# A change to a kernel

A Trainium2 kernel in raw Bass. Each change is traced through the code before it is run; then its result is given, and at the end why.

## The inputs

The reference program's inputs, by name, type and shape:

~~~text
x: float32 [16, 128, 128]
ctx_1024: float32 [16, 128, 128]
L0_xattn_igate_w: float32 [8, 384]
L0_xattn_igate_b: float32 [8]
L0_xattn_fgate_w: float32 [8, 384]
L0_xattn_fgate_b: float32 [8]
L0_xattn_ln_scale: float32 [128]
L0_ffn_k0: bool [256, 512]
L0_ffn_k1: bool [512, 512]
L0_ffn_k2: bool [512, 128]
L0_ffn_s0: float32 []
L0_ffn_s1: float32 []
L0_ffn_s2: float32 []
~~~

## The kernel

This version passes the check below. Parts that the changes do not touch are left out, as marked.

~~~python
from contextlib import ExitStack
import concourse.bass as bass
# ... lines 3 to 8 stand in the diff
B, S, D = 16, 128, 128
NH = 8
DH = D // NH
GB = 4
NG = B // GB
FG = 2
NF = B // FG
FFN_LAG = 5
SLOTS = B + FFN_LAG + 2
# ... lines 18 to 23 stand in the diff
ONE = DH
TOK = FG * S
XR = 3 * GB
# ... lines 27 to 43 stand in the diff
    return tuple([(i, m) for i, m in part if 0 <= i < NF] for part in (early, late))
SUMS = [at for n in range(SLOTS) for part in ffn_of_slot(n) for at in part]
HIDDEN_SUMS = [at for at in SUMS if at[1] < LAST]
def sums_to(f, m):
    return SUMS.index((f, m)) + 1
def hidden_to(f, m):
    return HIDDEN_SUMS.index((f, m)) + 1
def xattn_ffn(nc, x, ctx_in, igate_w, igate_b, fgate_w, fgate_b, ln_scale, k0, k1, k2, s0, s1, s2, running_max, out):
    with ExitStack() as stack:
        def sb(name, shape, dt=F32):
            return stack.enter_context(nc.sbuf_tensor(name, shape, dt))
        def ps(name, shape, dt=F32):
            return stack.enter_context(nc.psum_tensor(name, shape, dt))
        def sem(name):
            return stack.enter_context(nc.semaphore(name))
        ident = sb("ident", [128, 128])
        ident16 = sb("ident16", [128, 128], F16)
        gate_rows = sb("gate_rows", [2 * NH, 3 * D])
        wq = sb("wq", [128, 2, VW])
        wkv = sb("wkv", [128, 2, VW])
# ... lines 64 to 70 stand in the diff
        k0_in = sb("k0_in", [128, 2, F], U8)
        k1_in = sb("k1_in", [128, FT, F], U8)
        k2_in = sb("k2_in", [128, FT, D], U8)
        w0_half = sb("w0_half", [128, 2, F], F16)
        w0 = sb("w0", [128, F], F16)
        w1 = sb("w1", [128, FT, F], F16)
        w2 = sb("w2", [128, FT, D], F16)
        xs = sb("xs", [128, B, D])
        cs_in = sb("cs_in", [128, B, D])
        vals = sb("vals", [128, 2, GB, NH, VW])
        xn = sb("xn", [128, 2 * GB, D])
        st_q = sb("st_q", [128, GB, 6])
        mv_q = sb("mv_q", [128, GB, 2])
        ve_q = sb("ve_q", [128, GB])
        rs_q = sb("rs_q", [128, GB])
        qcT = sb("qcT", [128, 2, GB, 2, S])
        q_heads = sb("q_heads", [128, 2, GB, NH // 2, S])
        f_min = sb("f_min", [128, S])
        f_abs = sb("f_abs", [128, S])
        f_exp = sb("f_exp", [128, S])
# ... lines 91 to 97 stand in the diff
        maxb = sb("maxb", [128, 2, GB, NH, S])
        dmat = sb("dmat", [128, 2, NH, S])
        cmat = sb("cmat", [128, 2, NH, S])
        oT = sb("oT", [128, 2, 2, S])
        den = sb("den", [128, 2, NH])
        hatt = sb("hatt", [128, 2, D])
        st_h = sb("st_h", [128, 2, 6])
# ... lines 105 to 113 left out
        x2 = sb("x2", [128, 2, D])
        x2p = sb("x2p", [128, 2, 2, D], F16)
        x2T = sb("x2T", [128, 2, 2, TOK], F16)
        h1 = sb("h1", [128, FT, 2, TOK], F16)
        h2 = sb("h2", [128, FT, 2, TOK], F16)
        outb = sb("outb", [128, 2, FG, D])
# ... lines 120 to 126 stand in the diff
        gatew_loaded = sem("gatew_loaded")
        ffnw_loaded = sem("ffnw_loaded")
        ffns_loaded = sem("ffns_loaded")
        lns_loaded = sem("lns_loaded")
        ident_ready = sem("ident_ready")
        consts_ready = sem("consts_ready")
        q_heads_cleared = [sem(f"q_heads_cleared{p}") for p in range(2)]
# ... lines 134 to 138 left out
        w1_ready = sem("w1_ready")
        q_stats = sem("q_stats")
        q_rstd = sem("q_rstd")
        xn_ready = sem("xn_ready")
        vals_ready = sem("vals_ready")
        turned = sem("turned")
        turned_out = sem("turned_out")
        gates_ready = sem("gates_ready")
# ... lines 147 to 165 stand in the diff
        o_turned = sem("o_turned")
        o_read = sem("o_read")
        h_stats = sem("h_stats")
        h_centre = sem("h_centre")
        h_rstd = sem("h_rstd")
        x_stats = sem("x_stats")
# ... lines 172 to 177 left out
        x2T_ready = sem("x2T_ready")
# ... lines 179 to 181 left out
        out_ready = sem("out_ready")
        out_stored = [sem(f"out_stored{p}") for p in range(2)]
        dve_own = sem("dve_own")
        act_own = sem("act_own")
        pool_own = sem("pool_own")
        def group_rows(dram, g):
# ... lines 188 to 200 stand in the diff
                         outb[:, f % 2]).then_inc(out_stored[f % 2], 16)
        block = stack.enter_context(nc.Block())
        @block.sync
        def _(sp):
            def load_x(g):
                sp.dma_start(xs[:, GB * g:GB * (g + 1)], group_rows(x, g)).then_inc(x_loaded[g], 16)
            def load_ctx(g):
                sp.dma_start(cs_in[:, GB * g:GB * (g + 1)], group_rows(ctx_in, g)).then_inc(ctx_loaded[g], 16)
            load_x(0)
            for n, bias in enumerate((igate_b, fgate_b)):
                sp.dma_start(bias_in[:, n:n + 1], bias.rearrange("(h a) -> h a", a=1)).then_inc(gatew_loaded, 16)
            load_x(1)
            load_ctx(1)
            for k_dram, k_in in ((k0, k0_in), (k1, k1_in), (k2, k2_in)):
                sp.dma_start(k_in[:, :, :], k_dram.rearrange("(c p) n -> p c n", p=128)).then_inc(ffnw_loaded, 16)
            load_x(2)
            load_x(3)
            def spread_heads(g):
                sp.wait_ge(q_heads_cleared[g % 2], 1)
# ... lines 220 to 243 stand in the diff
                sp.wait_ge(out_stored[p], 16 * (NF // 2))
        @block.tensor
        def _(pe):
# ... lines 247 to 259 stand in the diff
                    pe.wait_ge(gatew_ready, 1)
                pe.wait_ge(turned_out, 2 * (g + 1))
                for n in range(2):
                    for part, w in enumerate((wq, wkv)):
                        for j in range(GB):
# ... lines 265 to 284 stand in the diff
                    if n >= 1:
                        pe.wait_ge(c_ready, 2 * (n - 1) + half + 1)
                    rows = slice(64 * half, 64 * (half + 1))
                    pe.matmul(pS[:, 4 * half:4 * half + 4].rearrange("p h s -> p (h s)"), qcT[rows, g % 2, j, 1],
                              q_heads[rows, g % 2, j].rearrange("p h s -> p (h s)"),
                              start=True, stop=True).then_inc(scores_ready, 1)
            def weigh(n):
                pe.wait_ge(vals_ready, n + 1)
                if n >= 1:
                    pe.wait_ge(o_read, n)
                for half in range(2):
                    pe.wait_ge(c_ready, 2 * n + half + 1)
                    for i in range(4):
                        h = 4 * half + i
                        last = pe.matmul(pO[32 * i:32 * i + VW, half], vals[:, n // GB % 2, n % GB, h],
                                         cmat[:, n % 2, h], start=True, stop=True)
                last.then_inc(pv_ready, 1)
            def turn_o(n):
                pe.wait_ge(oT_ready, n + 1)
                for half in range(2):
                    last = pe.transpose(pO[:, 2 + half], oT[:, n % 2, half], ident[:, :])
                last.then_inc(o_turned, 1)
            def turn_x2(n):
                f, j = divmod(n, FG)
                if j == 0 and f >= 2:
                    pe.wait_ge(x2T_ready, f - 1)
# ... lines 311 to 317 stand in the diff
                if at >= FB:
                    f_before, m_before = SUMS[at - FB]
                    if m_before == LAST:
                        pe.wait_ge(out_ready, f_before + 1)
                    else:
                        pe.wait_ge(ffn_low, hidden_to(f_before, m_before))
                bank = ffn_place(f, m)
                if m == LAST:
                    for j in range(FG):
                        for k in range(FT):
                            if j == 0 and k % FU == 0:
                                pe.wait_ge(ffn_low, hidden_to(f, LAST // 2 + k // FU))
                            for part in range(2):
                                last = pe.matmul(bank[:, 0, D * j:D * (j + 1)], h2[:, k, part, S * j:S * (j + 1)],
                                                 w2[:, k], start=(k == 0 and part == 0),
                                                 stop=(k == FT - 1 and part == 1))
                    last.then_inc(ffn_sums, 1)
                    return
                for u in range(FU):
                    tile = (FU * m + u) % FT
                    columns = slice(128 * tile, 128 * (tile + 1))
                    if m < LAST // 2:
                        if m == 0:
                            pe.wait_ge(w02_ready, 1)
                            pe.wait_ge(x2T_ready, f + 1)
                        for part in range(2):
# ... lines 344 to 350 stand in the diff
                            for part in range(2):
                                last = pe.matmul(bank[:, u], w1[:, k, columns], h1[:, k, part],
                                                 start=(k == 0 and part == 0), stop=(k == FT - 1 and part == 1))
                last.then_inc(ffn_sums, 1)
            def keep_busy(products):
                for _ in range(products):
                    pe.matmul(pF[FB - 1][:, 0, 0:128], ident[:, :], ident[:, :], start=True, stop=True)
            pe.wait_ge(ident_ready, 1)
            keep_busy(8)
            pe.wait_ge(consts_ready, 1)
            pe.wait_ge(gatew_loaded, 16 * 4)
            for part in range(3):
                last = pe.transpose(pF[0][0:D, 0, 2 * NH * part:2 * NH * (part + 1)], gate_rows[:, D * part:D * (part + 1)],
                                    ident[0:2 * NH, 0:2 * NH])
            for j in range(GB):
                last = pe.matmul(pF[0][32 * j:32 * j + VW, 0, 6 * NH:6 * NH + 2], ident[0:NH, 0:VW], bias_in[:, :], start=True, stop=True)
            last.then_inc(gatew_turned, 1)
            turn(0, 1)
            keep_busy(2)
# ... lines 370 to 385 stand in the diff
                early, late = ffn_of_slot(n)
                if prepare and k == 0 and n > 0:
# ... lines 388 to 399 stand in the diff
                    turn(g + 2, 0)
                for f, m in early:
                    ffn(f, m)
                if 0 <= n - 1 < B:
                    turn_o(n - 1)
                for f, m in late:
                    ffn(f, m)
        @block.scalar
        def _(act):
            own = [0]
            def step(ins):
                own[0] += 1
                ins.then_inc(act_own, 1)
                act.wait_ge(act_own, own[0])
            def turn_out(g, part):
# ... lines 415 to 438 stand in the diff
                act.activation(em_row(g), em_row(g), ACT.Copy, bias=EPS).then_inc(am_ready, 1)
            def decay(n, heads):
# ... lines 441 to 456 stand in the diff
            def take_o(n):
                act.wait_ge(pv_ready, n + 1)
                if n >= 2:
                    act.wait_ge(o_turned, n - 1)
                act.copy(oT[:, n % 2], pO[:, 0:2]).then_inc(oT_ready, 1)
            def x2_take_high(n):
# ... lines 463 to 465 left out
                act.copy(x2p[:, n % 2, 0], x2[:, n % 2]).then_inc(x2_high, 1)
# ... lines 467 to 472 left out
            act.dma_start(cs_in[:, 0:GB], group_rows(ctx_in, 0)).then_inc(ctx_loaded[0], 16)
            act.dma_start(gate_rows[0:NH, :], igate_w).then_inc(gatew_loaded, 16)
            act.dma_start(gate_rows[NH:2 * NH, :], fgate_w).then_inc(gatew_loaded, 16)
            act.dma_start(lns[:, :], ln_scale.rearrange("(a d) -> a d", a=1).broadcast_to([128, D])).then_inc(lns_loaded, 16)
            for i, s in enumerate((s0, s1, s2)):
                act.dma_start(s_in[:, i:i + 1], s.rearrange("(a d) -> a d", a=1).broadcast_to([128, 1])).then_inc(ffns_loaded, 16)
# ... lines 479 to 492 stand in the diff
                for f, m in ffn_of_slot(n - 1)[1]:
                    high(f, m)
# ... lines 495 to 520 stand in the diff
            def mark(ins):
                own[0] += 1
                ins.then_inc(dve_own, 1)
                return own[0]
            def step(ins):
                dve.wait_ge(dve_own, mark(ins))
            def q_statistics(n):
                if n >= B:
# ... lines 529 to 532 left out
            def q_moments(n, stats):
                if n >= B:
# ... lines 535 to 539 left out
            def norm_q(n):
                if n >= B:
# ... lines 542 to 546 left out
                dve.tensor_scalar(xn[:, n % (2 * GB)], xs[:, n], mv_q[:, n % GB, 0:1], rs_q[:, n % GB:n % GB + 1],
                                  ALU.subtract, ALU.mult).then_inc(xn_ready, 1)
            def forget_min(g):
                dve.wait_ge(gates_ready, g + 1)
                dve.tensor_scalar(f_min[:, :], pG[:, 1], gate_b[:, 1:2], 0.0, ALU.add, ALU.min).then_inc(f_min_ready, 1)
            def gate_scans(g):
                dve.wait_ge(f_ln_ready, g + 1)
# ... lines 554 to 574 stand in the diff
                    dve.wait_ge(pv_ready, n - 1)
                for half in range(2):
                    part = slice(4 * half, 4 * half + 4)
                    dve.wait_ge(scores_ready, 2 * n + half + 1)
                    dve.scalar_tensor_tensor(out=cmat[:, n % 2, part].rearrange("p h s -> p (h s)"),
                                             in0=pS[:, part].rearrange("p h s -> p (h s)"), scalar=QK_SCALE,
                                             in1=dmat[:, n % 2, part].rearrange("p h s -> p (h s)"),
                                             op0=ALU.mult, op1=ALU.mult).then_inc(c_ready, 1)
            def by_head(n):
                return pO[:, 2:4].rearrange("p a (i v) -> p (a i) v", v=VW)
            def normalizer_1(n):
                dve.wait_ge(o_turned, n + 1)
                dve.wait_ge(am_ready, n // GB + 1)
                return mark(dve.scalar_tensor_tensor(out=den[:, n % 2], in0=by_head(n)[:, :, ONE], scalar=EPS,
                                                     in1=em[:, n // GB % 2, n % GB, 0:NH],
                                                     op0=ALU.subtract, op1=ALU.max, reverse0=True))
            def normalizer_2(n, before):
                dve.wait_ge(dve_own, before)
                return mark(dve.scalar_tensor_tensor(out=den[:, n % 2], in0=by_head(n)[:, :, ONE], scalar=EPS,
                                                     in1=den[:, n % 2], op0=ALU.add, op1=ALU.max))
# ... lines 595 to 597 left out
            def head_out(n, before):
                dve.wait_ge(dve_own, before)
                dve.tensor_tensor(hatt[:, n % 2].rearrange("p (h d) -> p h d", d=DH), by_head(n)[:, :, 0:DH],
                                  den[:, n % 2].unsqueeze(2).broadcast_to([128, NH, DH]), ALU.mult).then_inc(o_read, 1)
# ... lines 602 to 607 left out
            def h_centred(n):
# ... lines 609 to 611 left out
                dve.scalar_tensor_tensor(out=hsc[:, n % 2], in0=hatt[:, n % 2], scalar=mv_h[:, n % 2, 0:1],
                                         in1=lns[:, :], op0=ALU.subtract, op1=ALU.mult).then_inc(h_centre, 1)
            def residual(n):
                if not 0 <= n < B:
# ... lines 616 to 620 left out
                dve.scalar_tensor_tensor(out=x1[:, n % XR], in0=hsc[:, n % 2], scalar=rs_h[:, n % 2:n % 2 + 1],
                                         in1=xs[:, n], op0=ALU.mult, op1=ALU.add).then_inc(x1_ready, 1)
# ... lines 623 to 628 left out
            def norm_x(n):
                if not 0 <= n < B:
# ... lines 631 to 633 left out
                dve.wait_ge(x_stats, n + 1)
                if n >= 2:
                    dve.wait_ge(x2_low, n - 1)
                dve.tensor_scalar(x2[:, e], x1[:, n % XR], mv_x[:, e, 0:1], rs_x[:, e:e + 1],
                                  ALU.subtract, ALU.mult).then_inc(x2_ready, 1)
            def take_x2T(f):
# ... lines 640 to 646 stand in the diff
                    if f >= 2:
                        dve.wait_ge(out_stored[f % 2], 16 * (f // 2))
                    dve.scalar_tensor_tensor(out=outb[:, f % 2].rearrange("p j d -> p (j d)"), in0=ffn_place(f, m)[:, 0],
                                             scalar=s_work[:, 7:8],
                                             in1=x1[:, FG * f % XR:FG * f % XR + FG].rearrange("p j d -> p (j d)"),
                                             op0=ALU.mult, op1=ALU.add).then_inc(out_ready, 1)
                    return
                dve.wait_ge(ffn_high, hidden_to(f, m))
                dve.scalar_tensor_tensor(out=hidden(f, m, 1), in0=ffn_place(f, m), scalar=0.0, in1=hidden(f, m, 0),
                                         op0=ALU.max, op1=ALU.subtract).then_inc(ffn_low, 1)
            def gate_cols(part):
                return pF[0][0:D, 0, 2 * NH * part:2 * NH * (part + 1)].rearrange("p (n h) -> p n h", n=2)
            dve.memset(q_heads[:, 0], 0.0).then_inc(q_heads_cleared[0], 1)
            step(dve.memset(wq[:, :, :], 0.0))
# ... lines 661 to 673 left out
            dve.wait_ge(gatew_turned, 1)
            step(dve.tensor_copy(gate_b[:, :], pF[0][:, 0, 6 * NH:6 * NH + 2]))
            step(dve.tensor_copy(wq[:, :, 0:NH], gate_cols(0)))
            step(dve.tensor_copy(wkv[:, :, 0:NH], gate_cols(1)))
            dve.tensor_tensor(wkv[:, :, 0:NH], gate_cols(2), wkv[:, :, 0:NH], ALU.add).then_inc(gatew_ready, 1)
            q_group(1)
# ... lines 680 to 690 stand in the diff
                before = ffn_of_slot(n - 1)[1]
                early, late = ffn_of_slot(n)
                behind = 0 <= n - 1 < B
                for f, m in before:
                    low(f, m)
                if prepare and k == 0 and n > 0:
                    forget_min(g + 1)
# ... lines 698 to 706 stand in the diff
                    take_x2T((n - FFN_LAG) // FG)
                q_at = q_statistics(n + 3 * GB)
                if behind:
                    at = normalizer_1(n - 1)
                if n >= 1:
                    norm_q(n + 3 * GB - 1)
# ... lines 713 to 720 left out
                if 0 <= n - 2 < B:
# ... lines 722 to 725 left out
                if 0 <= n - 2 < B:
# ... lines 727 to 734 left out
        def _(pool):
            own = [0]
            def step(ins):
                own[0] += 1
                ins.then_inc(pool_own, 1)
                pool.wait_ge(pool_own, own[0])
            def rstd(dst, var, work, scale):
                step(pool.tensor_scalar(work, var, LN_EPS, scale, ALU.add, ALU.mult))
                return pool.tensor_tensor(dst, work, minus_half[:, :], ALU.pow)
            def q_scale(n, count=1):
                if n >= B:
# ... lines 746 to 750 left out
                step(pool.tensor_scalar(ve_q[:, e:e + count], mv_q[:, e:e + count, 1], LN_EPS, None, ALU.add))
                pool.tensor_tensor(rs_q[:, e:e + count], ve_q[:, e:e + count],
                                   minus_half[:, :].broadcast_to([128, count]), ALU.pow).then_inc(q_rstd, count)
            def take_values(n):
                if n >= B:
                    return
                g, j = divmod(n, GB)
                if j == 0:
                    pool.wait_ge(ctx_loaded[g], 16)
# ... lines 760 to 774 stand in the diff
                if n >= 2:
                    pool.wait_ge(x1_ready, n - 1)
                rstd(rs_h[:, e:e + 1], mv_h[:, e, 1:2], ve_h[:, e:e + 1], 1.0).then_inc(h_rstd, 1)
            def x_scale(n):
                e = n % 2
                pool.wait_ge(x_stats, n + 1)
# ... lines 781 to 783 left out
            def x2_take_low(n):
                pool.wait_ge(x2_high, n + 1)
                pool.tensor_tensor(x2p[:, n % 2, 1], x2[:, n % 2], x2p[:, n % 2, 0], ALU.subtract).then_inc(x2_low, 1)
            def ffn_scalars():
                pool.wait_ge(ffns_loaded, 16 * 3)
                step(pool.tensor_scalar(s_work[:, 0:2], s_in[:, 0:2], 0.0, 2.0, ALU.is_ge, ALU.mult))
                step(pool.tensor_scalar(s_work[:, 0:2], s_work[:, 0:2], 1.0, None, ALU.subtract))
                step(pool.tensor_tensor(s_work[:, 2:4], s_work[:, 0:2], s_in[:, 0:2], ALU.mult))
                step(pool.tensor_scalar(s_work[:, 4:5], s_work[:, 0:1], W0_SCALE, None, ALU.mult))
                step(pool.tensor_scalar(s_work[:, 5:6], s_work[:, 1:2], 2.0 * W1_SCALE, None, ALU.mult))
                step(pool.tensor_scalar(s_work[:, 6:7], s_work[:, 1:2], -W1_SCALE, None, ALU.mult))
                step(pool.tensor_tensor(s_work[:, 7:8], s_work[:, 2:3], s_work[:, 3:4], ALU.mult))
                step(pool.tensor_tensor(s_work[:, 7:8], s_work[:, 7:8], s_in[:, 2:3], ALU.mult))
                pool.tensor_scalar(s_work[:, 7:8], s_work[:, 7:8], OUT_SCALE, None, ALU.mult).then_inc(ffns_ready, 1)
            def ffn_weights_0_2():
                pool.wait_ge(ffns_ready, 1)
                pool.wait_ge(ffnw_loaded, 16 * 3)
                for c in range(2):
                    step(pool.tensor_scalar(w0_half[:, c], k0_in[:, c], s_work[:, 4:5], None, ALU.mult))
                step(pool.tensor_tensor(w0[:, :], w0_half[:, 0], w0_half[:, 1], ALU.subtract))
                pool.tensor_scalar(w2[:, :, :], k2_in[:, :, :], 2.0, 1.0, ALU.mult, ALU.subtract).then_inc(w02_ready, 1)
            step(pool.memset(minus_half[:, :], -0.5))
            step(pool.memset(ident[:, :], 0.0))
            pool.affine_select(out=ident[:, :], in_=ident[:, :], compare_op=ALU.not_equal, fill=1.0, base=0,
# ... lines 808 to 816 stand in the diff
            pool.memset(q_heads[:, 1], 0.0).then_inc(q_heads_cleared[1], 1)
            q_scale(0, GB)
            ffn_scalars()
            q_scale(GB, GB)
            take_values(0)
            take_values(1)
            pool.wait_ge(m_ready, 1)
# ... lines 824 to 830 stand in the diff
                if 0 <= n - 3 < B:
                    x2_take_low(n - 3)
                q_scale(n + 3 * GB)
                if 0 <= n - 2 < B:
                    x_scale(n - 2)
                if 0 <= n - 1 < B:
# ... lines 837 to 839 left out
def kernel(**inputs):
# ... lines 841 to 845 left out
    for name in _INS:
        a = np.ascontiguousarray(inputs[name])
        arrays[f"in_{name}"] = a
        args.append(nc.dram_tensor(f"in_{name}", a.shape, mybir.dt.from_np(a.dtype), kind="ExternalInput").ap())
    running_max = nc.dram_tensor("running_max", [NG, 128, S], F32, kind="Internal").ap()
    out = nc.dram_tensor("out", [B, S, D], F32, kind="ExternalOutput").ap()
    xattn_ffn(nc, *args, running_max, out)
    result = run_bass_kernel_spmd(nc, [arrays], core_ids=[0])
    return result.results[0]["out"]
~~~

## The check

Each version is built for the chip and then run in the instruction-level simulator with its race detector on. The run must end, and the outputs must be finite and agree with the reference within bounds. A version can fail by a data race, a semaphore race, a deadlock, NaN or inf, wrong values, a read of memory that it has not written, or a refusal by the build. The simulator fills memory that was never written with NaN and refuses most reads of bytes that still belong to an earlier tile.

## Change 1, to the kernel above

~~~diff
--- before.py
+++ after.py
@@ -3,6 +3,7 @@
 from concourse import mybir
 F32 = mybir.dt.float32
 F16 = mybir.dt.float16
+BF16 = mybir.dt.bfloat16
 U8 = mybir.dt.uint8
 ALU = mybir.AluOpType
 ACT = mybir.ActivationFunctionType
@@ -18,6 +19,7 @@
 F = 512
 FT = F // 128
 FU = 2
+ACT_HEADS = 2
 FB = 3
 LAST = 2 * FT // FU
 VW = 32
@@ -27,17 +29,13 @@
 LN_EPS = 1e-5
 EPS = 1e-6
 LOWEST = -3.0e38
-DIRECT = (0, 1)
+DIRECT = GB
 NEVER = 1e30
 QK_SCALE = 1.0 / DH ** 0.5
 X2_SCALE = 2.0 ** 12
 W0_SCALE = 2.0 ** -4
 W1_SCALE = 2.0 ** -9
 OUT_SCALE = 8.0 / (X2_SCALE * W0_SCALE * W1_SCALE)
-def spread_to(n):
-    return sum(i not in DIRECT for i in range(n % (2 * GB), n + 1, 2 * GB))
-def masked_to(n):
-    return sum(i not in DIRECT for i in range(n + 1))
 def ffn_of_slot(n):
     f, r = divmod(n - FFN_LAG, FG)
     early, late = (([(f - 1, 3)], [(f, 0), (f, 1)]), ([(f - 1, LAST)], [(f, 2)]))[r]
@@ -64,7 +62,9 @@
         bias_in = sb("bias_in", [NH, 2])
         gate_b = sb("gate_b", [128, 2])
         lns = sb("lns", [128, D])
-        above = sb("above", [128, S])
+        ident_b = sb("ident_b", [128, 128], BF16)
+        above = sb("above", [128, S], BF16)
+        never = sb("never", [128, 2 * GB])
         minus_half = sb("minus_half", [128, 1])
         s_in = sb("s_in", [128, 3])
         s_work = sb("s_work", [128, 8])
@@ -91,7 +91,7 @@
         f_ln = sb("f_ln", [128, S])
         cumf = sb("cumf", [128, S])
         a_row = sb("a_row", [128, S])
-        max_row = sb("max_row", [128, 2, S])
+        max_row = sb("max_row", [128, 2, 2 * S])
         m_row = sb("m_row", [128, S])
         aT = sb("aT", [128, 2, GB, VW])
         em = sb("em", [128, 2, GB, VW])
@@ -120,7 +120,7 @@
         pG = ps("pG", [128, 4, S])
         pS = ps("pS", [128, NH, S])
         pO = ps("pO", [128, 4, S])
-        pX = ps("pX", [128, 2, 2, TOK], F16)
+        pX = ps("pX", [128, 2 * TOK], F32)
         pF = [ps(f"pF{i}", [128, 2, TOK], F32) for i in range(FB)]
         ctx_loaded = [sem(f"ctx_loaded{g}") for g in range(NG)]
         x_loaded = [sem(f"x_loaded{g}") for g in range(NG)]
@@ -147,19 +147,20 @@
         f_min_ready = sem("f_min_ready")
         f_ln_ready = sem("f_ln_ready")
         max_ready = sem("max_ready")
+        a_ready = sem("a_ready")
         m_ready = sem("m_ready")
         am_turned = sem("am_turned")
         aT_ready = sem("aT_ready")
         am_taken = sem("am_taken")
         am_ready = sem("am_ready")
         max_stored = sem("max_stored")
+        holes_filled = sem("holes_filled")
+        max_skewed = [[sem(f"max_skewed{p}{j}") for j in range(GB)] for p in range(2)]
         max_spread = [[sem(f"max_spread{p}{j}") for j in range(GB)] for p in range(2)]
         heads_spread = [sem(f"heads_spread{p}") for p in range(2)]
         scores_ready = sem("scores_ready")
         exp_ready = sem("exp_ready")
         direct_spread = sem("direct_spread")
-        direct_masked = sem("direct_masked")
-        masked = sem("masked")
         c_ready = sem("c_ready")
         pv_ready = sem("pv_ready")
         oT_ready = sem("oT_ready")
@@ -188,13 +189,31 @@
             return dram[GB * g:GB * (g + 1)].rearrange("b s d -> s b d")
         def ffn_place(f, m):
             return pF[SUMS.index((f, m)) % FB][:, :]
-        def direct_place(i, half):
-            if (i, half) == (1, 1):
-                return pO[:, :]
-            return pF[2 * i + half][:, :].rearrange("p a (h s) -> p (a h) s", s=S)
+        def direct_place(n, half):
+            bank = 2 * (n % 2) + half
+            if bank == FB:
+                return pX[:, :].rearrange("p (h s) -> p h s", s=S)
+            return pF[bank][:, :].rearrange("p a (h s) -> p (a h) s", s=S)
+        def turn_place(g, part):
+            if g == 1:
+                return pS[:, 0:4] if part == 1 else pS[:, 4:8]
+            return pG[:, :]
+        x2_turn = pX[:, :].bitcast(F16).rearrange("p (w e t) -> p w e t", w=2, e=2)
+        skewed = nc.dram_tensor("skewed", [2 * GB, (S + 1) * NH * S], F32, kind="Internal").ap()
+        padded_max = running_max.rearrange("(a b) (p q) s -> a (b p) (q s)", b=2, q=2)
+        def skew_runs(p, j):
+            return skewed[GB * p + j, 0:S * (NH * S + 1)].rearrange("(s c) -> s c", c=NH * S + 1)
+        def skew_rows(p, j):
+            return skewed[GB * p + j, 0:S * NH * S].rearrange("(s h t) -> s h t", h=NH, t=S)
+        def shifted_max(p, j):
+            rows = padded_max[p, 32 * j:32 * j + NH]
+            return bass.AP(tensor=rows.tensor, offset=rows.offset, ap=[[1, S], [2 * S, NH], [1, S]])
         def hidden(f, m, part):
             tile = FU * m % FT
             return (h1 if m < LAST // 2 else h2)[:, tile:tile + FU, part]
+        def spread_head(queue, g, h):
+            queue.dma_start(q_heads[DH * h:DH * (h + 1), g % 2, :, h % 4],
+                            qcT[DH * h:DH * (h + 1), g % 2, :, 0]).then_inc(heads_spread[g % 2], 16)
         def store(sp, f):
             sp.wait_ge(out_ready, f + 1)
             sp.dma_start(out[FG * f:FG * (f + 1)].rearrange("b s d -> s b d"),
@@ -220,24 +239,35 @@
                 if g >= 2:
                     sp.wait_ge(scores_ready, 2 * GB * (g - 1))
                 sp.wait_ge(turned_out, 2 * (g + 1))
-                for h in range(NH):
-                    sp.dma_start(q_heads[DH * h:DH * (h + 1), g % 2, :, h % 4],
-                                  qcT[DH * h:DH * (h + 1), g % 2, :, 0]).then_inc(heads_spread[g % 2], 16)
-            for g in range(NG):
-                spread_heads(g)
+                for h in range(ACT_HEADS if g == 0 else 0, NH):
+                    spread_head(sp, g, h)
+            spread_heads(0)
+            load_ctx(2)
+            load_ctx(3)
+            spread_heads(1)
+            sp.wait_ge(consts_ready, 1)
+            for p in range(2):
+                for j in range(GB):
+                    sp.dma_start(skew_runs(p, j)[:, NH * S:], never[:, GB * p + j:GB * p + j + 1]).then_inc(holes_filled, 16)
+            for g in range(1, NG):
                 p = g % 2
                 sp.wait_ge(max_ready, g + 1)
-                sp.dma_start(running_max[g], max_row[:, p, :]).then_inc(max_stored, 16)
-                sp.wait_ge(max_stored, 16 * (g + 1))
-                if g >= 2:
+                if g >= 3:
+                    sp.wait_ge(max_skewed[p][GB - 1], 16 * (g // 2))
+                sp.dma_start(padded_max[p], max_row[:, p, :]).then_inc(max_stored, 16)
+                if g == 1:
+                    sp.wait_ge(holes_filled, 16 * 2 * GB)
+                sp.wait_ge(max_stored, 16 * g)
+                for j in range(GB):
+                    sp.dma_start(skew_runs(p, j)[:, 0:NH * S].rearrange("s (h t) -> s h t", t=S),
+                                 shifted_max(p, j)).then_inc(max_skewed[p][j], 16)
+                if g >= 3:
                     sp.wait_ge(exp_ready, GB * (g - 1))
                 for j in range(GB):
-                    if GB * g + j not in DIRECT:
-                        sp.dma_start(maxb[:, p, j], running_max[g:g + 1, 32 * j:32 * j + NH].broadcast_to(
-                            [128, NH, S])).then_inc(max_spread[p][j], 16)
-                if g == 0:
-                    load_ctx(2)
-                    load_ctx(3)
+                    sp.wait_ge(max_skewed[p][j], 16 * ((g + 1) // 2))
+                    sp.dma_start(maxb[:, p, j], skew_rows(p, j)).then_inc(max_spread[p][j], 16)
+                if g + 1 < NG:
+                    spread_heads(g + 1)
             for f in range(NF):
                 store(sp, f)
             for p in range(2):
@@ -247,13 +277,14 @@
             def turn(g, part):
                 if part == 1:
                     pe.wait_ge(ctx_loaded[g], 16)
-                    if g >= 1:
+                    if g >= 2:
                         pe.wait_ge(am_taken, g)
                 else:
                     pe.wait_ge(xn_ready, GB * (g + 1))
-                    pe.wait_ge(turned_out, 2 * g + 1)
+                    if g != 1:
+                        pe.wait_ge(turned_out, 2 * g + 1)
                 for n in range(GB * g, GB * (g + 1)):
-                    last = pe.transpose(pG[:, n % GB], cs_in[:, n] if part == 1 else xn[:, n % (2 * GB)], ident[:, :])
+                    last = pe.transpose(turn_place(g, part)[:, n % GB], cs_in[:, n] if part == 1 else xn[:, n % (2 * GB)], ident[:, :])
                 last.then_inc(turned, 1)
             def gates(g):
                 if g == 0:
@@ -265,20 +296,34 @@
                             last = pe.matmul(pG[32 * j:32 * j + VW, n], w[:, n, :], qcT[:, g % 2, j, part],
                                              start=(part == 0), stop=(part == 1))
                 last.then_inc(gates_ready, 1)
-            def turn_am(g):
+            def turn_a(g):
+                pe.wait_ge(a_ready, g + 1)
+                if g >= 1:
+                    pe.wait_ge(am_taken, g)
+                pe.transpose(pG[:, 2], a_row[:, :], ident[:, :]).then_inc(am_turned, 1)
+            def turn_m(g):
                 pe.wait_ge(m_ready, g + 1)
-                pe.transpose(pG[:, 2], a_row[:, :], ident[:, :])
                 pe.transpose(pG[:, 3], m_row[:, :], ident[:, :]).then_inc(am_turned, 1)
-            def spread_max(i, half):
-                g, j = divmod(DIRECT[i], GB)
-                pe.wait_ge(max_ready, g + 1)
-                for h in range(4 * half, 4 * half + 4):
-                    row = 32 * j + h
-                    last = pe.matmul(direct_place(i, half)[:, h % 4], ident[:, row:row + 1].broadcast_to([128, 128]),
-                                     max_row[:, g % 2], start=True, stop=True)
+            def bar(n):
+                if n >= 2:
+                    pe.wait_ge(exp_ready, n - 1)
+                for half in range(2):
+                    pe.matmul(direct_place(n, half), ident_b[:, :], above[:, :].unsqueeze(1).broadcast_to([128, 4, S]),
+                              start=True, stop=False)
+            def spread_max(pair, half):
+                pe.wait_ge(max_ready, 1)
+                for i in range(4):
+                    h = 4 * half + i
+                    for n in (2 * pair, 2 * pair + 1):
+                        rows = slice(32 * n, 32 * (n + 1))
+                        last = pe.matmul(direct_place(n, half)[:, i],
+                                         ident[rows, 32 * n + h:32 * n + h + 1].broadcast_to([32, 128]),
+                                         max_row[rows, 0, 0:S], start=False, stop=(i == 3))
                 last.then_inc(direct_spread, 1)
             def scores(n):
                 g, j = divmod(n, GB)
+                if n == 0:
+                    pe.wait_ge(turned_out, 4)
                 if j == 0:
                     pe.wait_ge(heads_spread[g % 2], 16 * NH * (g // 2 + 1))
                 for half in range(2):
@@ -311,7 +356,7 @@
                 pe.wait_ge(x2_high, n + 1)
                 pe.wait_ge(x2_low, n + 1)
                 for part in range(2):
-                    last = pe.transpose(pX[:, f % 2, part, S * j:S * (j + 1)], x2p[:, n % 2, part], ident16[:, :])
+                    last = pe.transpose(x2_turn[:, f % 2, part, S * j:S * (j + 1)], x2p[:, n % 2, part], ident16[:, :])
                 last.then_inc(x2_turned, 1)
             def ffn(f, m):
                 at = SUMS.index((f, m))
@@ -344,7 +389,7 @@
                             last = pe.matmul(bank[:, u], w0[:, columns], x2T[:, f % 2, part],
                                              start=(part == 0), stop=(part == 1))
                     else:
-                        pe.wait_ge(w1_ready, 1)
+                        pe.wait_ge(w1_ready, 2)
                         for k in range(FT):
                             if u == 0 and k % FU == 0:
                                 pe.wait_ge(ffn_low, hidden_to(f, k // FU))
@@ -370,16 +415,17 @@
             turn(0, 0)
             keep_busy(2)
             gates(0)
-            keep_busy(10)
+            turn(1, 1)
+            keep_busy(4)
+            bar(0)
+            bar(1)
+            turn(1, 0)
+            turn_a(0)
             spread_max(0, 0)
-            turn_am(0)
             spread_max(0, 1)
-            spread_max(1, 0)
-            spread_max(1, 1)
+            turn_m(0)
+            gates(1)
             scores(0)
-            turn(1, 1)
-            turn(1, 0)
-            gates(1)
             for n in range(SLOTS):
                 g, k = divmod(n, GB)
                 prepare = n < B and g + 1 < NG
@@ -388,12 +434,20 @@
                     gates(g + 1)
                 if 0 < n < B:
                     scores(n)
-                if prepare and (k == 1 and g > 0 or n == 2):
-                    turn_am(g + 1)
+                if prepare and (k == 1 and g > 0):
+                    turn_a(g + 1)
+                    turn_m(g + 1)
                 if k == 3 and g + 2 < NG:
                     turn(g + 2, 1)
                 if 0 <= n - 1 < B:
                     weigh(n - 1)
+                if n == 1:
+                    turn_a(1)
+                    turn_m(1)
+                    bar(2)
+                    bar(3)
+                    spread_max(1, 0)
+                    spread_max(1, 1)
                 if 0 <= n - 4 < B:
                     turn_x2(n - 4)
                 if k == 3 and g + 2 < NG:
@@ -415,24 +469,27 @@
                 act.wait_ge(turned, 2 * g + 2 - part)
                 if part == 1 and g >= 2:
                     act.wait_ge(scores_ready, 2 * GB * (g - 1))
-                act.copy(qcT[:, g % 2, :, part], pG[:, :]).then_inc(turned_out, 1)
+                act.copy(qcT[:, g % 2, :, part], turn_place(g, part)).then_inc(turned_out, 1)
             def gate_logs(g):
                 act.wait_ge(f_min_ready, g + 1)
                 step(act.activation(f_abs[:, :], pG[:, 1], ACT.Abs, bias=gate_b[:, 1:2]))
                 step(act.activation(f_exp[:, :], f_abs[:, :], ACT.Exp, scale=-1.0))
                 act.activation(f_ln[:, :], f_exp[:, :], ACT.Ln, bias=1.0).then_inc(f_ln_ready, 1)
-            def ffn_weights_1():
+            def ffn_weights_1(part):
                 act.wait_ge(ffns_ready, 1)
                 act.wait_ge(ffnw_loaded, 16 * 3)
-                act.activation(w1[:, :, :], k1_in[:, :, :], ACT.Identity, bias=s_work[:, 6:7],
+                rows = slice(2 * part, 2 * part + 2)
+                act.activation(w1[:, rows, :], k1_in[:, rows, :], ACT.Identity, bias=s_work[:, 6:7],
                                scale=s_work[:, 5:6]).then_inc(w1_ready, 1)
             def em_row(g):
                 return em[:, g % 2].rearrange("p j h -> p (j h)")
-            def gate_out(g):
-                act.wait_ge(am_turned, g + 1)
+            def take_a(g):
+                act.wait_ge(am_turned, 2 * g + 1)
+                act.copy(aT[:, g % 2].rearrange("p j h -> p (j h)"), pG[:, 2]).then_inc(aT_ready, 1)
+            def take_m(g):
+                act.wait_ge(am_turned, 2 * g + 2)
                 if g >= 2:
                     act.wait_ge(o_read, GB * (g - 1))
-                act.copy(aT[:, g % 2].rearrange("p j h -> p (j h)"), pG[:, 2]).then_inc(aT_ready, 1)
                 act.activation(em_row(g), pG[:, 3], ACT.Exp, scale=-1.0).then_inc(am_taken, 1)
             def em_guard(g):
                 act.wait_ge(am_taken, g + 1)
@@ -441,16 +498,17 @@
                 if n >= B:
                     return
                 g, j = divmod(n, GB)
-                if n in DIRECT:
-                    act.wait_ge(direct_masked, 2 * DIRECT.index(n) + heads[-1] // 4 + 1)
+                if n < DIRECT:
+                    act.wait_ge(direct_spread, 2 * (n // 2) + heads[0] // 4 + 1)
                 if heads[0] == 0:
                     act.wait_ge(aT_ready, g + 1)
-                    if n not in DIRECT:
-                        act.wait_ge(masked, masked_to(n))
+                    if n >= DIRECT:
+                        act.wait_ge(max_spread[g % 2][j], 16 * ((g + 1) // 2))
                     if n >= 2:
                         act.wait_ge(c_ready, 2 * (n - 1))
                 for h in heads:
-                    last = act.activation(dmat[:, n % 2, h], maxb[:, g % 2, j, h], ACT.Exp,
+                    source = direct_place(n, h // 4)[:, h % 4] if n < DIRECT else maxb[:, g % 2, j, h]
+                    last = act.activation(dmat[:, n % 2, h], source, ACT.Exp,
                                           bias=aT[:, g % 2, j, h:h + 1], scale=-1.0)
                 if heads[-1] == NH - 1:
                     last.then_inc(exp_ready, 1)
@@ -479,14 +537,20 @@
             act.wait_ge(consts_ready, 1)
             turn_out(0, 1)
             turn_out(0, 0)
+            for h in range(ACT_HEADS):
+                if h == 0:
+                    act.wait_ge(q_heads_cleared[0], 1)
+                    act.wait_ge(turned_out, 2)
+                spread_head(act, 0, h)
             gate_logs(0)
-            ffn_weights_1()
-            gate_out(0)
+            turn_out(1, 1)
+            turn_out(1, 0)
+            take_a(0)
             decay(0, range(NH // 2))
             decay(0, range(NH // 2, NH))
-            turn_out(1, 1)
-            turn_out(1, 0)
+            take_m(0)
             em_guard(0)
+            gate_logs(1)
             for n in range(SLOTS):
                 g, k = divmod(n, GB)
                 prepare = n < B and g + 1 < NG
@@ -495,26 +559,27 @@
                 if prepare and k == 0 and n > 0:
                     gate_logs(g + 1)
                 if prepare and k == 1 and g > 0:
-                    gate_out(g + 1)
+                    take_a(g + 1)
+                    take_m(g + 1)
                     em_guard(g + 1)
-                if n == 1:
-                    take_o(0)
                 if k == 3 and g + 2 < NG:
                     turn_out(g + 2, 1)
-                if 1 <= n - 1 < B:
+                if 0 <= n - 1 < B:
                     take_o(n - 1)
                 if k == 3 and g + 2 < NG:
                     turn_out(g + 2, 0)
                 if n == 2:
-                    gate_out(1)
+                    take_a(1)
+                    take_m(1)
                     em_guard(1)
-                decay(n + 1, range(NH))
+                for half in range(2):
+                    decay(n + 1, range(4 * half, 4 * half + 4))
                 for f, m in ffn_of_slot(n)[0]:
                     high(f, m)
                 if 0 <= n - 3 < B:
                     x2_take_high(n - 3)
-                if n == 0:
-                    gate_logs(1)
+                if n in (1, 2):
+                    ffn_weights_1(n - 1)
         @block.vector
         def _(dve):
             own = [0]
@@ -554,21 +619,18 @@
                 dve.wait_ge(f_min_ready, g + 1)
                 step(dve.tensor_tensor_scan(cumf[:, :], f_min[:, :], f_ln[:, :], 0.0, ALU.add, ALU.subtract))
                 if g >= 1:
-                    dve.wait_ge(am_turned, g)
-                step(dve.scalar_tensor_tensor(out=a_row[:, :], in0=pG[:, 0], scalar=gate_b[:, 0:1], in1=cumf[:, :],
-                                              op0=ALU.add, op1=ALU.subtract))
-                if g >= 2:
-                    dve.wait_ge(max_stored, 16 * (g - 1))
-                dve.tensor_tensor_scan(max_row[:, g % 2], a_row[:, :], a_row[:, :], LOWEST,
+                    dve.wait_ge(am_turned, 2 * g)
+                dve.scalar_tensor_tensor(out=a_row[:, :], in0=pG[:, 0], scalar=gate_b[:, 0:1], in1=cumf[:, :],
+                                         op0=ALU.add, op1=ALU.subtract).then_inc(a_ready, 1)
+                dve.wait_ge(a_ready, g + 1)
+                if g == 2:
+                    dve.wait_ge(direct_spread, 4)
+                if g >= 3:
+                    dve.wait_ge(max_stored, 16 * (g - 2))
+                dve.tensor_tensor_scan(max_row[:, g % 2, 0:S], a_row[:, :], a_row[:, :], LOWEST,
                                        ALU.max, ALU.max).then_inc(max_ready, 1)
                 dve.wait_ge(max_ready, g + 1)
-                dve.tensor_tensor(m_row[:, :], cumf[:, :], max_row[:, g % 2], ALU.add).then_inc(m_ready, 1)
-            def direct_mask(i, half):
-                g, j = divmod(DIRECT[i], GB)
-                dve.wait_ge(direct_spread, 2 * i + half + 1)
-                dve.wait_ge(consts_ready, 1)
-                dve.tensor_tensor(maxb[:, g % 2, j, 4 * half:4 * half + 4], direct_place(i, half),
-                                  above[:, :].unsqueeze(1).broadcast_to([128, 4, S]), ALU.max).then_inc(direct_masked, 1)
+                dve.tensor_tensor(m_row[:, :], cumf[:, :], max_row[:, g % 2, 0:S], ALU.add).then_inc(m_ready, 1)
             def make_c(n):
                 dve.wait_ge(exp_ready, n + 1)
                 if n >= 2:
@@ -640,7 +702,7 @@
                 dve.wait_ge(x2_turned, FG * (f + 1))
                 if f >= 2:
                     dve.wait_ge(ffn_sums, sums_to(f - 2, LAST // 2 - 1))
-                dve.tensor_copy(x2T[:, f % 2], pX[:, f % 2]).then_inc(x2T_ready, 1)
+                dve.tensor_copy(x2T[:, f % 2], x2_turn[:, f % 2]).then_inc(x2T_ready, 1)
             def low(f, m):
                 if m == LAST:
                     dve.wait_ge(ffn_sums, sums_to(f, m))
@@ -680,11 +742,8 @@
             forget_min(0)
             norm_group(1)
             gate_scans(0)
-            direct_mask(0, 0)
-            direct_mask(0, 1)
-            direct_mask(1, 0)
-            direct_mask(1, 1)
             q_group(2)
+            forget_min(1)
             for n in range(SLOTS):
                 g, k = divmod(n, GB)
                 prepare = n < B and g + 1 < NG
@@ -698,9 +757,8 @@
                 if n < B:
                     make_c(n)
                 if n == 0:
-                    forget_min(1)
+                    gate_scans(1)
                     norm_group(2)
-                    gate_scans(1)
                 if prepare and k == 0 and n > 0:
                     gate_scans(g + 1)
                 if (n - FFN_LAG) % FG == 0 and 0 <= n - FFN_LAG < B:
@@ -760,15 +818,6 @@
                 if n >= 2 * GB:
                     pool.wait_ge(pv_ready, n - 2 * GB + 1)
                 pool.tensor_copy(vals[:, g % 2, j, :, 0:DH], cs_in[:, n].rearrange("p (h d) -> p h d", d=DH)).then_inc(vals_ready, 1)
-            def mask(n):
-                if n >= B:
-                    return
-                g, j = divmod(n, GB)
-                if n in DIRECT:
-                    return
-                pool.wait_ge(max_spread[g % 2][j], 16 * spread_to(n))
-                pool.affine_select(out=maxb[:, g % 2, j], in_=maxb[:, g % 2, j], compare_op=ALU.is_ge, fill=NEVER,
-                                   base=0, pattern=[[0, NH], [1, S]], channel_multiplier=-1).then_inc(masked, 1)
             def h_scale(n):
                 e = n % 2
                 pool.wait_ge(h_stats, n + 1)
@@ -808,9 +857,12 @@
                                pattern=[[-1, 128]], channel_multiplier=1).then_inc(ident_ready, 1)
             pool.wait_ge(ident_ready, 1)
             step(pool.tensor_copy(ident16[:, :], ident[:, :]))
+            step(pool.tensor_copy(ident_b[:, :], ident[:, :]))
             step(pool.memset(above[:, :], NEVER))
-            step(pool.affine_select(out=above[:, :], in_=above[:, :], compare_op=ALU.is_gt, fill=LOWEST,
+            step(pool.affine_select(out=above[:, :], in_=above[:, :], compare_op=ALU.is_gt, fill=0.0,
                                     base=0, pattern=[[-1, S]], channel_multiplier=1))
+            step(pool.memset(max_row[:, :, S:], NEVER))
+            step(pool.memset(never[:, :], NEVER))
             step(pool.memset(vals[:, :, :, :, DH:VW], 0.0))
             pool.memset(vals[:, :, :, :, ONE:ONE + 1], 1.0).then_inc(consts_ready, 1)
             pool.wait_ge(consts_ready, 1)
@@ -824,7 +876,6 @@
             ffn_weights_0_2()
             q_scale(2 * GB, GB)
             for n in range(SLOTS):
-                mask(n + 2)
                 if n < 2:
                     take_values(n + 2)
                 take_values(n + GB)
~~~

### Trace

1. Hunks in order.
- Constants: `BF16`, `ACT_HEADS = 2`, `DIRECT = GB`; `spread_to` and `masked_to` go.
- SBUF: `ident_b`, bf16 `above`, `never`, `max_row` widened to [128,2,256].
- PSUM: `pX` becomes [128,512] F32, one bank as before.
- Semaphores: `a_ready`, `holes_filled` and `max_skewed` come; `direct_masked` and `masked` go.
- Helpers: `direct_place`, `turn_place`, `x2_turn`, the DRAM `skewed` views, `spread_head`.
- SP: six heads for g=0, hole filling, skewed stores, and `maxb` loads only for g>=1.
- PE: `turn` loses waits for g=1; `turn_am` splits into `turn_a` and `turn_m`; `bar` and an accumulating `spread_max` are added; the prologue is reordered.
- ACT: two head DMAs, `take_a`/`take_m`, PSUM sources in `decay`, `w1` in two parts.
- DVE: new waits in `gate_scans`, `direct_mask` removed, `forget_min(1)` moved.
- Pool: `mask` removed, new constants.

2. Does the skew give the old mask? Element (s,h,t) goes to flat 1025s+128h+t = 1024s+128h+(s+t), with value `padded[h][s+t]`. For s+t<128 it is position s+t of head h, holding its own maximum. For s+t>=128 it is position s+t-128 < s of the next head, holding the 1e30 padding. For head 0 of row s, row s-1 covers positions 0 to s-2, and the hole 1025(s-1)+1024 is position s-1. The last run ends at 131198 and the last hole is 131199, inside 132096. The largest source index is 254 of 256. The padding and `never` are written before `consts_ready`, which SP waits for. The values hold.

3. Skew reuse. At g=3, p=1, SP rewrites `skewed` with no direct wait for the g=1 reads. It does wait `max_ready` 4. DVE reaches `gate_scans(3)` at slot 8, after `make_c(7)` waited `exp_ready` 8, and `decay(7)` waited `max_spread[1][3]`. The earlier decays cover the other j. `maxb[:,1]` is guarded by `exp_ready` 8. `max_skewed` targets are 16, 16 and 32 for g=1,2,3. Ordered.

4. `max_row`. g=2 overwrites parity 0 after `direct_spread` 4, the last PE read. g=3 overwrites parity 1 after `max_stored` 16, which is g=1's store; the g=2 store is issued only after SP saw 16. This closes.

5. Direct banks. n=0 uses pF0 and pF1; n=1 uses pF2 and pX; n=2 and n=3 repeat these. `bar` sets a whole 512-column bank with start=True, then the four head products add with start=False, the flag rule the Trainium skill's PSUM page gives. `bar(2)` waits `exp_ready` 1, `bar(3)` waits 2. In `spread_max`, rows 32n with K=32 put n=0 and n=1 in different banks, so those two row tiles do not share one. `turn_x2(0)` in slot 4 writes pX after `weigh(3)` waited `c_ready` 8, hence after decay 3. The first `ffn` on pF is in slot 5. `decay` waits `direct_spread` 1,2 for n=0,1 and 3,4 for n=2,3. Closed.

6. Heads. ACT adds 2×16 and SP 6×16, so `heads_spread[0]` reaches 128. ACT waits for `q_heads_cleared[0]` and `turned_out` 2. Fine.

7. Can the prologue hang? PE: `turn(1,1)`, bars, `turn(1,0)` (needs `norm_group(1)`, before `gate_scans(0)`), `turn_a(0)`, spreads, `turn_m(0)`, `gates(1)` (needs `turned_out` 4, issued by ACT before `take_a(0)`), `scores(0)`. DVE `forget_min(1)` then gets `gates_ready` 2. In slot 1, `turn_m(1)` needs `gate_scans(1)` from DVE slot 0, and `bar(3)` needs `decay(1)` from ACT slot 0. No cycle appears.

8. `turn(1,*)` writes the two pS banks, one per part; `scores(0)` waits `turned_out` 4. No overlap there.

9. Does the split of `turn_am` keep engines apart in `pG`? `pG` is [128,4,128] F32, exactly 2 KiB, one bank. `turn_a` does `pe.transpose(pG[:, 2], a_row...)` and increments `am_turned` to 1. ACT then passes `act.wait_ge(am_turned, 2 * g + 1)` and reads `pG[:, 2]`. PE goes on to `turn_m(0)`, whose only wait is `m_ready` 1, signalled by DVE, which never waits for ACT's copy. It writes `pG[:, 3]`. `aT_ready` is waited only by ACT in `decay`. So the ACT read and the PE write of one bank, same partitions, have no order. Before, one increment followed both transposes.

10. `gates(1)` next. Its waits are `turned_out` 4 only, `gatew_ready` being for g=0. ACT issues `turn_out(1,0)` before `take_a(0)`, two half decays and `take_m(0)`, so `turned_out` 4 says nothing of the reads of `pG[:, 2]` and `pG[:, 3]`. The old path had `turn(1,1)` wait `am_taken` 1 first; now that wait is `if g >= 2`. `gates(1)` writes `pG[:, 0]` and `pG[:, 1]` in the same bank directly after `turn_m(0)`, while `take_m(0)` comes after eight activations. DVE's `forget_min(1)` reads `pG[:, 1]` with no order to `take_m(0)` either.

11. Do the byte ranges save it? Columns 2 and 3 are disjoint from 0 and 1, so no byte is shared. The Trainium skill's PSUM page says two engines in one bank and quadrant collide even at disjoint columns, reads against reads included, and that guards must go by bank. The kernel keeps that rule elsewhere: `weigh` writes `pO[:, 0:2]` but waits `o_read`, which covers DVE reads of `pO[:, 2:4]`. The disjoint columns do not close the question.

12. Later groups. At slots 5 and 9, `turn_a` and `turn_m` follow each other and `take_a` can meet `turn_m` again. `turn(2,1)` waits `am_taken` 2, so only the a/m pair and group 1's gates are exposed. `take_a(2)` rewriting `aT` parity 0 in slot 5 is safe, since `decay(5)` waited `c_ready` 8.

13. Weighing. Skew, mask, counts and bank reuse for the direct elements hold. What remains is the `pG` bank: `turn_m(0)` against `take_a(0)`, then `gates(1)` against both takes, unordered on every schedule. The forecast is a PSUM bank conflict reported as a race, met first in the prologue; the doubt is whether the detector judges by bank or by bytes.

Verdict before the run: it fails with a data race (chance of passing: 27 in 100).

### Result

The version was refused by the build.

~~~text
ValueError: Your last dimension for skewed ap.ap=[[1025, 128]] isn't contiguous! This results in O(n) DMAs for 1 element each. Fix or silence with `dma_start(..., allow_slow_non_contiguous=True)` or `with nc.allow_non_contiguous_dma(reason=...)`, which add [1, 1] padding
  line 903, in kernel: xattn_ffn(nc, *args, running_max, out)
  line 222, in xattn_ffn: @block.sync
  line 251, in _: sp.dma_start(skew_runs(p, j)[:, NH * S:], never[:, GB * p + j:GB * p + j + 1]).then_inc(holes_filled, 16)
~~~

## Trying a fix

The message names `skewed`, the DRAM side of the hole-filling DMA in `block.sync`. The added slice `skew_runs(p, j)[:, NH * S:]` keeps column 1024 alone out of runs of `c = NH * S + 1 = 1025`. Its unit dimension is gone in the message, leaving `[[1025, 128]]`: 128 single elements, 1025 apart, with no contiguous last dimension. A repair must give each run a contiguous piece that ends at its hole. Columns 1023 and 1024 serve: the skewed stores rewrite column 1023, and SP issues them only after `holes_filled` 128. Starting at the hole instead would need a shifted view. Two source columns at `GB * p + j` would overrun `never` at 7, so columns 0 and 1 serve all eight fills. `shifted_max`, the stores of columns 0 to 1023 and `skew_rows` already end in unit-step runs of 128.

~~~diff
--- before.py
+++ after.py
@@ -249,5 +249,5 @@
             for p in range(2):
                 for j in range(GB):
-                    sp.dma_start(skew_runs(p, j)[:, NH * S:], never[:, GB * p + j:GB * p + j + 1]).then_inc(holes_filled, 16)
+                    sp.dma_start(skew_runs(p, j)[:, NH * S - 1:], never[:, 0:2]).then_inc(holes_filled, 16)
             for g in range(1, NG):
                 p = g % 2
~~~

Both sides become [128, 2] with a unit-step last dimension, and the last element stays at 131199, inside 132096. The count stays 8 × 16 = 128. The second write of column 1023 is ordered by `sp.wait_ge(holes_filled, 16 * 2 * GB)`, and every hole keeps `NEVER`. The open risk is the fault that steps 9 and 10 describe: `take_a(0)` and `take_m(0)` unordered against PE writes in the bank of `pG`, should the detector judge by bank. Chance of passing: 54 in 100.

The patched version failed with a data race.

~~~text
PsumBankConflict: PSUM bank conflict (core 0): PE WRITE(pG) and the earlier Activation READ(pG) both use PSUM bank 0, partitions 0-31, and nothing orders them: the earlier instruction is Activation instruction #17 and engine PE is only synchronized with Activation instructions through #14. Two engines may not access one 2048-byte PSUM bank within the same 32-partition quadrant at the same time, reads included and whether or not their bytes overlap (here partitions 0-127 on Activation and 0-127 on PE): the bank is one single-ported RAM per partition and the hardware does not arbitrate. On trn2 the NEFF runs to completion and NRT reports TRAINIUM_NC_ERROR_TYPE_PSUM_COLLISION (NRT_EXEC_COMPLETED_WITH_ERR, code 1004), a colliding read can return corrupted data and a colliding Activation or DVE write is mostly dropped; measured for every pairing of a PE write, an Activation read or write and a DVE read or write in one block, clean across quadrants and across banks. Order the two with a semaphore wait, or put them on different banks. (neuron-cc's scheduler fences such pairs, in a pass conc
~~~

### A second try, on top of the first

The build fault is gone; the race it hid, left open as a risk in the first forecast, now shows. Steps 9 and 10 found it. Counting loads and head DMAs, Activation #17 is `take_a(0)` and #14 is `f_ln`. PE has not seen `turned_out` 4, so its write is `turn_m(0)`. The split of `turn_am` set this off. `turn_m(0)` needs `aT_ready` 1, and `gates(1)`, having lost the wait in `turn(1, 1)`, needs `am_taken` 1. Group 1 cannot use the `aT_ready` wait: `take_a(1)` follows `decay(2)`, which needs `direct_spread` 3, issued after `turn_m(1)`. Groups 1 to 3 transpose both rows back to back, so there `take_a` waits for both transposes, `am_turned` at `2 * g + 2`.

~~~diff
--- before.py
+++ after.py
@@ -288,4 +288,6 @@
                 last.then_inc(turned, 1)
             def gates(g):
+                if g == 1:
+                    pe.wait_ge(am_taken, 1)
                 if g == 0:
                     pe.wait_ge(gatew_ready, 1)
@@ -304,4 +306,6 @@
             def turn_m(g):
                 pe.wait_ge(m_ready, g + 1)
+                if g == 0:
+                    pe.wait_ge(aT_ready, 1)
                 pe.transpose(pG[:, 3], m_row[:, :], ident[:, :]).then_inc(am_turned, 1)
             def bar(n):
@@ -485,5 +489,5 @@
                 return em[:, g % 2].rearrange("p j h -> p (j h)")
             def take_a(g):
-                act.wait_ge(am_turned, 2 * g + 1)
+                act.wait_ge(am_turned, 2 * g + (1 if g == 0 else 2))
                 act.copy(aT[:, g % 2].rearrange("p j h -> p (j h)"), pG[:, 2]).then_inc(aT_ready, 1)
             def take_m(g):
~~~

Every Activation read of `pG` columns 2 and 3 is now ordered against the PE writes beside it, and `forget_min(1)` follows through `gates_ready` 2. The new risk is a deadlock, but `take_a(0)` needs only PE work before `turn_m(0)`, and `take_m(0)` needs `direct_spread` 2 and `am_turned` 2, both issued before `gates(1)`. For later groups `turn_m` waits for nothing from `take_a`. Another bank conflict or wrong values further on remain possible, since the run stopped early. Chance of passing: 77 in 100.

The patched version passed the check.

The pass bears out both patches together; the patched version was not run on a chip. Together they end the refusal and the reported race. The first patch satisfies the builder's rule without removing the cost behind it: each fill still writes 128 separate runs, now of two elements instead of one. The first try's word "must" is too strong, since the message also offers `allow_slow_non_contiguous=True`, which keeps the single elements. The waits in `gates(1)` and in `take_a` for groups 1 to 3 were never tested alone. The patch gives up overlaps, among them `turn_m(0)` with `take_a(0)`, and `gates(1)` with `decay(0)` and `take_m(0)`. From group 2 on, it also gives up an `aT` copy taken before the second transpose. For group 1 the longer wait in `take_a` adds no order: `decay(2)` has already waited for `direct_spread` 3, which PE signals after `turn_m(1)`.

## Why change 1 failed

In this raw Bass kernel the builder demands that the last dimension of a DMA's access pattern does not skip over elements unless the slow form is allowed explicitly. That rule comes from the message; the Trainium skill's DMA page gives the cost behind it, one descriptor per element for a strided last dimension. The addresses were already the intended ones, so what was refused was inefficiency, not a wrong result. Before the change there was no `skewed` tensor and no fill of single elements: `maxb` was loaded from whole rows of `running_max`, and Pool's `mask` put `NEVER` in afterwards.

The second fault falls under the rule for PSUM on the Trainium skill's PSUM page: accesses by two engines to one bank and quadrant need an order, whichever bytes they touch. One increment after both transposes, and the wait for `am_taken` before group 1's next writes to `pG`, had given that order.

On a chip. The build refuses this version, so no program exists and nothing reaches a chip.

The trace in hindsight. Step 2 went past the first fault. It computed the hole's address, `1025(s-1)+1024`, and closed with "The values hold", taking for granted that the builder accepts a DMA of those addresses. No step checked the shape of the new DMA operands, although the length of 1 at step 1025 is readable from `skew_runs`.

Steps 9 to 11 were right about the gap behind it. The build stopped the first run before any race could show, and the run after the first try reported `turn_m(0)` against `take_a(0)`. That also settles the doubt of step 13: for accesses by two engines to PSUM the detector judges by bank and quadrant, not by bytes. No run showed the pair of step 10, `gates(1)` against the takes, on its own. Step 13 ranked the gap as the first failure, although a refusal by the build comes before any race.

The counts recomputed (131198, 131199, `heads_spread` 128, `max_skewed` 16, 16, 32) agree with the code.

To carry over. When a change adds a DMA on a sliced or rearranged DRAM view, write out the final [step, count] list with size-1 dimensions dropped and check that the last dimension does not skip over elements, or allow the slow form on purpose, as the message offers. Do this before tracing races, because a build refusal comes first; then trace the races all the same, because the refusal can hide one.
